# A change to a kernel

A Trainium2 kernel in raw Bass. Each change is traced through the code before it is run; then its result is given, and at the end why.

## The inputs

From the reference program:

~~~python
kernel_name = 'mk_hybrid_d1_jaxref_r4_156df9'
~~~

The reference program's inputs, by name, type and shape:

~~~text
L0_attn_a_x: float32 [2, 2048, 256]
L0_attn_a_Wq: float32 [16, 256, 16]
L0_attn_a_Wk: float32 [16, 256, 16]
L0_attn_a_Wv: float32 [16, 256, 16]
L0_attn_b_in_proj_w: float32 [8, 1024, 256]
L0_attn_b_conv_w: float32 [8, 512, 1, 4]
L0_attn_b_conv_b: float32 [8, 512]
L0_attn_b_out_proj_w: float32 [8, 256, 512]
L0_attn_b_router_w1: float32 [128, 256]
L0_attn_b_router_w2: float32 [8, 128]
L0_ffn_weight: float32 [256, 256]
~~~

## The kernel

This version passes the check below. Parts that the changes do not touch are left out, as marked.

~~~python
from contextlib import ExitStack
import numpy as np
import concourse.bass as bass
from concourse import mybir
F32 = mybir.dt.float32
F32R = mybir.dt.float32r
BF16 = mybir.dt.bfloat16
ALU = mybir.AluOpType
ACT = mybir.ActivationFunctionType
AX = mybir.AxisListType
P = 128
BATCH, SEQ, EMB = 2, 2048, 256
TOK = BATCH * SEQ
TILES = TOK // P
SBLK = TOK // 512
KC = EMB // P
HEADS, DH = 16, 16
GRP = 4
NGRP = HEADS // GRP
QBLK = SEQ // 512
# ... lines 21 to 26 left out
SPLIT_Q = (0, 0, 0, 1, 1, 2)
SPLIT_K = (0, 1, 2, 0, 1, 0)
QK_ROWS = DH * len(SPLIT_Q)
MAX_ROWS = 3 * GRP
S_ROWS = QK_ROWS + MAX_ROWS
# ... lines 32 to 37 left out
class Chain:
    def __init__(self, eng, sem, base=0):
        self.eng, self.sem, self.base, self.n = eng, sem, base, 0
    def __call__(self, ins):
        ins.then_inc(self.sem, 1)
        self.n += 1
        self.eng.wait_ge(self.sem, self.base + self.n)
def pipeline(eng, step):
    with eng.Fori(0, SBLK // 2 - 1) as h:
        for j in range(2):
            step(h * 2 + j, j, True, False)
    step(SBLK - 2, 0, False, False)
    step(SBLK - 1, 1, False, True)
class Norm:
    def __init__(self, env, name, sb, ps, used=None, per=1, outputs=None):
        sem = env["sem"]
        self.used, self.per = used, per
        self.env, self.res, self.outputs = env, env["res"], outputs
        self.stats = sb("stats", [P, 2, 4, 6])
        self.mean, self.var, self.tmp = (sb(n, [P, 2, 4]) for n in ("mean", "var", "tmp"))
        self.rstd, self.root, self.sq, self.scaled = (sb(n, [P, 2, 4]) for n in ("rstd", "root", "sq", "scaled"))
        self.eps, self.nhalf, self.threehalf, self.power = (sb("n_" + n, [P, 4]) for n in ("eps", "nhalf", "threehalf", "power"))
        self.xn = sb("xn", [P, 2, 4, EMB])
        if outputs is None:
# ... lines 62 to 70 stand in the diff
        return self.xt_lo[:, j] if self.outputs is None else self.outputs[1][:, :, bass.ds(i * 512, 512)]
    def constants(self, pool):
        for buf, value in ((self.eps, EPS), (self.nhalf, -0.5), (self.threehalf, 1.5), (self.power, -0.5)):
            pool.memset(buf[:], value).then_inc(self.set_s, 1)
        pool.wait_ge(self.set_s, 4)
    def root_of(self, pool, i, j):
        link = Chain(pool, self.root_chain_s, i * 6)
        y, sq, sc = self.root[:, j], self.sq[:, j], self.scaled[:, j]
        pool.wait_ge(self.var_ready_s, i + 1)
        link(pool.tensor_tensor(sc, self.var[:, j], self.eps[:], ALU.add))
        link(pool.tensor_tensor(y, sc, self.power[:], ALU.pow))
        link(pool.tensor_tensor(sq, y, y, ALU.mult))
        link(pool.tensor_tensor(sq, sq, sc, ALU.mult))
        link(pool.tensor_tensor(sq, sq, self.nhalf[:], ALU.mult))
        link(pool.tensor_tensor(sq, sq, self.threehalf[:], ALU.add))
        pool.tensor_tensor(self.rstd[:, j], y, sq, ALU.mult).then_inc(self.root_done_s, 1)
    def norm(self, dve, i, j):
        link = Chain(dve, self.var_chain_s, i * 6)
# ... lines 89 to 94 left out
        link(dve.tensor_tensor(mean, even, odd, ALU.add))
        link(dve.tensor_scalar(mean, mean, 0.5, None, ALU.mult))
        link(dve.tensor_tensor(tmp, even, odd, ALU.subtract))
        link(dve.scalar_tensor_tensor(out=tmp, in0=tmp, scalar=0.25, in1=tmp, op0=ALU.mult, op1=ALU.mult))
        link(dve.tensor_tensor(var, st[:, :, 2], st[:, :, 5], ALU.add))
        dve.scalar_tensor_tensor(out=var, in0=var, scalar=1.0 / EMB, in1=tmp, op0=ALU.mult, op1=ALU.add)\
           .then_inc(self.var_ready_s, 1)
    def apply(self, dve, i, j):
        dve.wait_ge(self.root_done_s, i + 1)
# ... lines 104 to 107 left out
        ins.then_inc(self.normed_s, 1)
    def turn(self, pe, i, j):
        pe.wait_ge(self.normed_s, i + 1)
        pe.wait_ge(self.low_done_s, i + 1)
        for c in range(KC):
            for t in range(4):
                ins = pe.transpose(self.ps_t[:, c, t * P:(t + 1) * P], self.xn[:, j, t, c * P:(c + 1) * P],
                                   self.env["ident"][:])
        ins.then_inc(self.transposed_s, 1)
    def high(self, act, i, j):
        act.wait_ge(self.transposed_s, i + 1 + 2)
        if self.used is not None:
            act.wait_ge(self.used, (i + 1) * self.per)
        act.activation(self.hi(i, j), self.ps_t[:], ACT.Copy).then_inc(self.high_done_s, 1)
    def low(self, dve, i, j):
        dve.wait_ge(self.high_done_s, i + 1)
        dve.tensor_tensor(self.lo(i, j), self.ps_t[:], self.hi(i, j).bitcast(F32), ALU.subtract)\
           .then_inc(self.low_done_s, 1)
    def wait_parts(self, pe, i):
        pe.wait_ge(self.low_done_s, i + 1 + 1)
def phase_project(nc, env, x, wq_t, wk_t, wv_t, qk_parts):
    with ExitStack() as ctx:
        def sb(name, shape, dt=F32):
            return ctx.enter_context(nc.sbuf_tensor("pj_" + name, shape, dt))
        def ps(name, shape):
            return ctx.enter_context(nc.psum_tensor("pj_" + name, shape, F32))
        def sem(name):
            return env["sem"]("pj_" + name)
# ... lines 136 to 145 left out
        projected, first_done, rest_done, mid_done, low_done = (
# ... lines 147 to 149 left out
        with nc.Block() as block:
            @block.sync
            def _(sp):
                for j in range(2):
                    sp.sem_inc(stored[j], 64)
# ... lines 155 to 160 left out
                def step(i, p, more, last):
                    for j in range(4):
                        dst = qk_parts[j // 2, :, (j % 2) * P:(j % 2 + 1) * P, bass.ds(i * 512, 512)]
                        sp.wait_ge(low_done, i * 4 + j + 1 + 4)
# ... lines 165 to 168 left out
            @block.scalar
            def _(act):
                act.sem_inc(v_done, 2)
                act.wait_ge(loaded_w, 48)
                act.activation(w_hi[:], w_raw[:], ACT.Copy).then_inc(w_hi_done, 1)
                norm.high(act, 0, 0)
                def step(i, p, more, last):
                    if not last:
                        norm.high(act, i + 1, 1 - p)
                    act.wait_ge(stored[p], (i - p) * 32 + 64)
                    for j in range(4):
                        act.wait_ge(projected, i * 6 + j + 1 + 12)
                        act.activation(part[:, p, j, 0], ps_p[:, j], ACT.Copy).then_inc(first_done, 1)
                    for j in range(2):
                        act.wait_ge(projected, i * 6 + j + 5 + 12)
                        act.activation(v_all[:, bass.ds(i * 4 + 2 * j, 2), :, :].rearrange("p a h d -> p (a h d)"),
                                       ps_p[:, 4 + j], ACT.Copy).then_inc(v_done, 1)
                    for j in range(4):
                        act.wait_ge(rest_done, i * 4 + j + 1 + 4)
                        act.activation(part[:, p, j, 1], rest[:, j], ACT.Copy).then_inc(mid_done, 1)
                pipeline(act, step)
            @block.gpsimd
            def _(pool):
                pool.sem_inc(low_done, 4)
# ... lines 193 to 195 left out
                def step(i, p, more, last):
                    if more:
                        norm.root_of(pool, i + 2, p)
                    for j in range(4):
                        pool.wait_ge(mid_done, i * 4 + j + 1)
                        pool.tensor_tensor(part[:, p, j, 2], rest[:, j], part[:, p, j, 1], ALU.subtract)\
                            .then_inc(low_done, 1)
                pipeline(pool, step)
            @block.vector
            def _(dve):
                dve.sem_inc(rest_done, 4)
# ... lines 207 to 214 left out
                def step(i, p, more, last):
                    if not last:
# ... lines 217 to 219 left out
                    for j in range(4):
                        dve.wait_ge(first_done, i * 4 + j + 1)
                        dve.wait_ge(low_done, i * 4 + j + 1)
# ... lines 223 to 226 left out
            @block.tensor
            def _(pe):
                pe.sem_inc(norm.transposed_s, 2)
                pe.sem_inc(norm.low_done_s, 1)
                pe.sem_inc(projected, 12)
                pe.wait_ge(loaded_c, env["const_dmas"] * 16)
                norm.turn(pe, 0, 0)
                pe.wait_ge(w_lo_done, 1)
                def step(i, p, more, last):
                    if not last:
                        norm.turn(pe, i + 1, 1 - p)
# ... lines 238 to 241 left out
                        n = 0
                        for c in range(KC):
                            cols = slice((j % 2) * P, (j % 2 + 1) * P)
                            for a, b in ((w_hi, hi), (w_hi, lo), (w_lo, hi)):
                                ins = pe.matmul(ps_p[:, j], a[:, j // 2, c, cols], b[:, c],
                                                start=(n == 0), stop=(n == 3 * KC - 1))
                                n += 1
                        ins.then_inc(projected, 1)
                    for j in range(2):
                        pe.wait_ge(v_done, i * 2 + j + 1)
                        for t in range(2):
                            n = 0
                            tok = slice((2 * j + t) * P, (2 * j + t + 1) * P)
                            for c in range(KC):
                                for a, b in ((hi, w_hi), (lo, w_hi), (hi, w_lo)):
                                    ins = pe.matmul(ps_p[:, 4 + j, t * EMB:(t + 1) * EMB], a[:, c, tok], b[:, 2, c],
                                                    start=(n == 0), stop=(n == 3 * KC - 1))
# ... lines 259 to 287 stand in the diff
        def sb(name, shape, dt=F32):
            return ctx.enter_context(nc.sbuf_tensor("at_" + name, shape, dt))
        sem = env["sem"]
        ident, identb, mask_q, mask_k = env["ident"], env["identb"], env["mask_q"], env["mask_k"]
        res, v_all = env["res"], env["v_all"]
        kb = [sb(f"k{b}", [S_ROWS, GRP, SEQ], BF16) for b in range(BATCH)]
        qb = [sb(f"q{b}", [S_ROWS, GRP, SEQ], BF16) for b in range(BATCH)]
        vb = [sb(f"v{b}", [P, KTILES, GRP, 32]) for b in range(BATCH)]
        probs = sb("probs", [P, 2, GRP, 512])
        o_t = sb("o_t", [P, 512])
        mx = sb("mx", [P, 4, GRP, QBLK])
        nm = sb("nm", [P, 4, GRP])
        nm_r = sb("nm_r", [P, 4, GRP])
# ... lines 301 to 325 stand in the diff
            @block.sync
            def _(sp):
                for b in range(BATCH):
                    sp.dma_start(kb[b][QK_ROWS:S_ROWS], max_rows).then_inc(rows_set, 16)
                def load(b, g):
                    for t, (buf, split) in enumerate(((qb[b], SPLIT_Q), (kb[b], SPLIT_K))):
                        for r, p in enumerate(split):
                            src = qk_parts[t, p, bass.ts(g, GRP * DH), b * SEQ:(b + 1) * SEQ]
                            sp.dma_start(buf[DH * r:DH * (r + 1)], src.rearrange("(j d) t -> d j t", d=DH))\
                              .then_inc(qk_loaded[b], 16)
                load(0, 0)
                load(1, 0)
                with sp.Fori(1, NGRP) as g:
                    for b in range(BATCH):
                        sp.wait_ge(valued, item_end(b, g))
                        load(b, g)
                sp.wait_ge(valued, item_end(0, NGRP))
                load(0, 0)
                sp.wait_ge(qk_loaded[0], (NGRP + 1) * QK_DMAS * 16)
            @block.gpsimd
            def _(pool):
                for b in range(BATCH):
                    pool.memset(vb[b][:, :, :, DH:], 1.0).then_inc(v_ones, 1)
                for g in steps(pool, NGRP):
                    for b in range(BATCH):
                        if not first(g):
                            pool.wait_ge(valued, item_end(b, g))
                        for t in range(KTILES):
                            ins = pool.tensor_copy(vb[b][:, t, :, 0:DH], v_all[:, b * KTILES + t, bass.ts(g, GRP), :])
                        ins.then_inc(v_copied[b], 1)
# ... lines 356 to 410 stand in the diff
                                pe.wait_ge(v_copied[b], g + 1)
# ... lines 412 to 418 stand in the diff
                                                probs[:, v % 2, h, 0:512 - j * P],
                                                start=(u == 0), stop=(u == 4 * q + 3))
# ... lines 421 to 503 stand in the diff
    with ExitStack() as ctx:
        def sb(n, shape, dt=F32):
            return ctx.enter_context(nc.sbuf_tensor(f"{name}_{n}", shape, dt))
        def ps(n, shape):
            return ctx.enter_context(nc.psum_tensor(f"{name}_{n}", shape, F32))
        def sem(n):
            return env["sem"](f"{name}_{n}")
        ident, ones, res = env["ident"], env["ones"], env["res"]
        w_raw = sb("w_raw", [P, KC, EMB])
        w_tern = sb("w_tern", [P, KC, EMB], F32R)
        below = sb("below", [P, KC, EMB])
        absum = sb("absum", [P, 1])
        scale, half, nhalf = sb("scale", [P, 1]), sb("half", [P, 1]), sb("nhalf", [P, 1])
        ps_f = ps("ps_f", [P, 4, EMB])
        ps_w = ps("ps_w", [P, 512])
        ps_a = ps("ps_a", [P, 4, EMB])
        loaded, summed, total, tern = sem("loaded"), sem("summed"), sem("total"), sem("tern")
        made, added, chain = sem("made"), sem("added"), sem("chain")
        turned, joined, stored = sem("turned"), sem("joined"), sem("stored")
        norm = Norm(env, name + "_n", sb, ps, made)
        with nc.Block() as block:
            @block.sync
            def _(sp):
                sp.dma_start(w_raw[:], w_t.rearrange("(c p) n -> p c n", p=P)).then_inc(loaded, 16)
                if out is not None:
# ... lines 529 to 533 left out
            @block.scalar
            def _(act):
                if untranspose:
                    for s in range(SBLK):
                        act.wait_ge(turned, s + 1)
                        act.activation(res[:, 4 * s:4 * s + 4, :], ps_a[:], ACT.Copy).then_inc(joined, 1)
                norm.high(act, 0, 0)
                def step(i, p, more, last):
                    if not last:
                        norm.high(act, i + 1, 1 - p)
                pipeline(act, step)
            @block.gpsimd
            def _(pool):
# ... lines 547 to 549 left out
                def step(i, p, more, last):
# ... lines 551 to 553 left out
            @block.vector
            def _(dve):
                dve.sem_inc(added, 1)
                link = Chain(dve, chain)
                dve.wait_ge(loaded, 16)
                link(dve.tensor_reduce(absum[:], w_raw[:], AX.XY, ALU.add, apply_absolute_value=True))
# ... lines 560 to 575 left out
                def step(i, p, more, last):
                    if not last:
# ... lines 578 to 580 left out
                    dve.wait_ge(made, i + 1 + 2)
                    r = res[:, bass.ds(i * 4, 4), :]
                    dve.scalar_tensor_tensor(out=r, in0=ps_f[:], scalar=scale[:, 0:1], in1=r,
                                             op0=ALU.mult, op1=ALU.add).then_inc(added, 1)
# ... lines 585 to 587 left out
            @block.tensor
            def _(pe):
                pe.sem_inc(norm.transposed_s, 2)
                pe.sem_inc(norm.low_done_s, 1)
                pe.sem_inc(made, 2)
                pe.wait_ge(summed, 1)
                pe.matmul(ps_w[:, 0:1], ones[:], half[:], start=True, stop=True).then_inc(total, 1)
                if untranspose:
                    for s in range(SBLK):
                        if s:
                            pe.wait_ge(joined, s)
                        for t in range(4):
                            for c in range(KC):
                                ins = pe.transpose(ps_a[:, t, c * P:(c + 1) * P],
                                                   transposed_block(res, s)[:, c, t * P:(t + 1) * P], ident[:])
                        ins.then_inc(turned, 1)
                norm.turn(pe, 0, 0)
                pe.wait_ge(tern, 1)
                def step(i, p, more, last):
                    if not last:
                        norm.turn(pe, i + 1, 1 - p)
# ... lines 609 to 617 left out
                    ins.then_inc(made, 1)
                pipeline(pe, step)
def phase_router(nc, env, w1_t, w2_t, comb_t):
    with ExitStack() as ctx:
        def sb(n, shape, dt=F32):
            return ctx.enter_context(nc.sbuf_tensor("rt_" + n, shape, dt))
        def ps(n, shape):
            return ctx.enter_context(nc.psum_tensor("rt_" + n, shape, F32))
        def sem(n):
            return env["sem"]("rt_" + n)
        ident, res, ht_hi, ht_lo = env["ident"], env["res"], env["ht_hi"], env["ht_lo"]
# ... lines 629 to 651 left out
        moved, turned, kept = sem("moved"), sem("turned"), sem("kept")
        chain, stored, idx_done = sem("chain"), sem("stored"), sem("idx")
        with nc.Block() as block:
            @block.sync
            def _(sp):
# ... lines 657 to 663 left out
            @block.gpsimd
            def _(pool):
                pool.iota(idx[:], pattern=[[0, TILES], [1, EXPERTS]], base=0, channel_multiplier=0,
# ... lines 667 to 670 left out
                def step(i, p, more, last):
                    if more:
                        norm.root_of(pool, i + 2, p)
                    pool.wait_ge(turned, i + 1)
                    pool.tensor_copy(res_cur[:, p], res[:, bass.ds(i * 4, 4), :]).then_inc(moved, 1)
                pipeline(pool, step)
            @block.scalar
            def _(act):
                act.sem_inc(silu_done, 1)
                act.sem_inc(kept, 1)
                act.wait_ge(loaded, 32)
                act.activation(w1_hi[:], w1_raw[:], ACT.Copy).then_inc(w1_hi_done, 1)
                norm.high(act, 0, 0)
                def step(i, p, more, last):
                    if not last:
# ... lines 686 to 689 left out
                    act.wait_ge(turned, i + 1 + 2)
                    act.activation(transposed_block(res, i), ps_b[:], ACT.Copy).then_inc(kept, 1)
                pipeline(act, step)
                act.wait_ge(shifted, 1)
                act.activation(ex[:], cand[:], ACT.Exp).then_inc(exp_done, 1)
            @block.vector
            def _(dve):
                link = Chain(dve, chain)
# ... lines 698 to 703 left out
                def step(i, p, more, last):
                    if not last:
# ... lines 706 to 714 left out
                def pick(out, top):
                    link(dve.tensor_reduce(top[:], lg[:], AX.X, ALU.max))
                    link(dve.tensor_tensor(out[:], lg[:], wide(top), ALU.not_equal))
                    link(dve.scalar_tensor_tensor(out=out[:], in0=out[:], scalar=float(EXPERTS), in1=idx[:],
                                                  op0=ALU.mult, op1=ALU.add))
                    link(dve.tensor_reduce(m2[:], out[:], AX.X, ALU.min))
                    link(dve.tensor_tensor(out[:], out[:], wide(m2), ALU.is_equal))
                link(dve.tensor_copy(lg[:], ps_l[:]))
                link(dve.tensor_reduce(m1[:], lg[:], AX.X, ALU.max))
# ... lines 724 to 726 left out
                link(dve.scalar_tensor_tensor(out=lg[:], in0=pick1[:], scalar=NEG, in1=lg[:],
                                              op0=ALU.mult, op1=ALU.add))
                pick(pick2, m1)
                link(dve.tensor_tensor(pick1[:], pick1[:], pick2[:], ALU.add))
                dve.wait_ge(exp_done, 1)
                link(dve.tensor_tensor(ex[:], ex[:], pick1[:], ALU.mult))
                link(dve.tensor_reduce(m1[:], ex[:], AX.X, ALU.add))
# ... lines 734 to 737 left out
            @block.tensor
            def _(pe):
                pe.sem_inc(norm.transposed_s, 2)
                pe.sem_inc(norm.low_done_s, 1)
                pe.sem_inc(logit, 2)
                pe.sem_inc(turned, 2)
                norm.turn(pe, 0, 0)
                pe.wait_ge(w1_lo_done, 1)
                def step(i, p, more, last):
                    if not last:
                        norm.turn(pe, i + 1, 1 - p)
# ... lines 749 to 759 left out
                    for t in range(4):
                        for c in range(KC):
                            ins = pe.transpose(ps_b[:, c, t * P:(t + 1) * P], res_cur[:, p, t, c * P:(c + 1) * P],
                                               ident[:])
                    ins.then_inc(turned, 1)
# ... lines 765 to 771 left out
                for half in range(2):
                    ins = pe.transpose(ps_c[:, half], ex[:, half * 16:(half + 1) * 16, :]
                                       .rearrange("p a e -> p (a e)"), ident[:])
                ins.then_inc(comb_turned, 1)
def phase_mixture(nc, env, win_t, conv_w, conv_b, wout_t, comb_t, keep_hist):
    with ExitStack() as ctx:
        def sb(n, shape, dt=F32):
            return ctx.enter_context(nc.sbuf_tensor("mx_" + n, shape, dt))
        def ps(n, shape):
            return ctx.enter_context(nc.psum_tensor("mx_" + n, shape, F32))
        def sem(n):
            return env["sem"]("mx_" + n)
# ... lines 784 to 802 left out
        ps_x, ps_z = ps("ps_x", [P, 2, 512]), ps("ps_z", [P, 2, 512])
        ps_o = ps("ps_o", [P, 2, KC, 512])
# ... lines 805 to 807 left out
        def w_out(buf, par, ch, half):
            at = WIN + ch * EMB + half * P
# ... lines 810 to 817 left out
        def walk(eng, pair):
            for par in range(2):
                e = pair * 2 + par
# ... lines 821 to 825 left out
        with nc.Block() as block:
            @block.sync
            def _(sp):
# ... lines 829 to 836 left out
                def turn(pair, last):
                    for par, e, s, j, n, prev in walk(sp, pair):
                        if isinstance(s, int) and s == 0:
                            sp.wait_ge(w_lo_done, (e + 1) * CCH)
                            load_weights(EXPERTS - 1 if last and par else e + 1)
# ... lines 842 to 846 left out
                with sp.Fori(0, EXPERTS // 2 - 1) as pair:
                    turn(pair, False)
                turn(EXPERTS // 2 - 1, True)
            @block.tensor
            def _(pe):
                pe.sem_inc(o_made, ACT_BUFS)
                def gated_in(par, e, s, j, n, c):
                    k = n * CCH + c
                    if s is not None and c == 0:
                        pe.wait_ge(w_lo_done, (e + 1) * CCH)
                    tok = bass.ds(s * 512, 512)
                    for out, made, freed, col in ((ps_x, x_made, x_copied, INNER), (ps_z, z_made, gated, 0)):
# ... lines 859 to 865 left out
                        ins.then_inc(made, 1)
                def project_out(par, j, n, c):
# ... lines 868 to 871 left out
                    for half in range(KC):
                        hi, lo = (w_out(w, par, c, half) for w in (w_hi, w_lo))
                        for i, (a, b) in enumerate(((hi, act_hi), (hi, act_lo), (lo, act_hi))):
                            ins = pe.matmul(ps_o[:, j, half], a, b[:, c], start=(c == 0 and i == 0),
                                            stop=(c == CCH - 1 and i == 2))
                    ins.then_inc(o_made, 1)
                with pe.Fori(0, EXPERTS // 2) as pair:
                    for par, e, s, j, n, prev in walk(pe, pair):
                        for c in range(CCH):
# ... lines 881 to 883 left out
                            elif prev is not None:
                                project_out(prev, 1 - j, n - 1, c + 1)
                    for c in range(1, CCH):
                        project_out(1, 1, (pair + 1) * 2 * SBLK - 1, c)
            @block.scalar
            def _(act):
                act.sem_inc(x_copied, 2)
                act.sem_inc(gated, 2)
                act.sem_inc(silu_done, 2)
                act.wait_ge(w_loaded, 32)
                act.activation(w_hi[:, 0], w_raw[:], ACT.Copy).then_inc(w_hi_done, CCH)
# ... lines 895 to 899 left out
                def cut(n, c):
# ... lines 901 to 903 left out
                    act.activation(act_hi[:, c], act_x[:, c % 2], ACT.Copy).then_inc(hi_done, 1)
                with act.Fori(0, EXPERTS // 2) as pair:
                    for par, e, s, j, n, prev in walk(act, pair):
                        for c in range(CCH):
# ... lines 908 to 910 left out
                            act.activation(xin[:, c, HIST:], ps_x[:, c % 2], ACT.Copy).then_inc(x_copied, 1)
# ... lines 912 to 916 left out
                            elif prev is not None:
                                silu(n - 1, CCH - 1)
                            if isinstance(s, int) and s == 1:
# ... lines 920 to 923 left out
                                act.activation(w_hi[:, 1 - par, at], w_raw[:, at], ACT.Copy).then_inc(w_hi_done, 1)
                            if c > 1:
                                cut(n, c - 2)
                            elif prev is not None:
                                cut(n - 1, c + 2)
                    last = (pair + 1) * 2 * SBLK - 1
                    cut(last, CCH - 2)
                    silu(last, CCH - 1)
                    cut(last, CCH - 1)
            @block.vector
            def _(dve):
                dve.sem_inc(hist_done, CCH)
                dve.sem_inc(mul_done, 2)
                dve.sem_inc(weighted, 2)
# ... lines 938 to 941 left out
                def convolve(e, s, j, n, c):
# ... lines 943 to 950 left out
                    dve.tensor_scalar(out, xin[:, c, 0:512], w(0), bias, ALU.mult, ALU.add).then_inc(tap, 1)
                    for i in range(1, TAPS):
                        dve.wait_ge(tap, k * TAPS + i)
                        dve.scalar_tensor_tensor(out=out, in0=xin[:, c, i:i + 512], scalar=w(i), in1=out,
                                                 op0=ALU.mult, op1=ALU.add).then_inc(tap, 1)
# ... lines 956 to 962 left out
                def weigh(j, n):
                    dve.wait_ge(o_made, (n + 1) * CCH + ACT_BUFS)
                    dve.wait_ge(added, n + 1)
                    dve.tensor_tensor(part[:], ps_o[:, j], comb[:, j].unsqueeze(1).to_broadcast([P, KC, 512]),
                                      ALU.mult).then_inc(weighted, 1)
                with dve.Fori(0, EXPERTS // 2) as pair:
                    for par, e, s, j, n, prev in walk(dve, pair):
                        for c in range(CCH):
# ... lines 971 to 973 left out
                            elif prev is not None:
                                multiply(n - 1, CCH - 1)
                            if c == CCH - 1 and prev is not None:
                                dve.wait_ge(comb_loaded[1 - j], (n + j) * 8)
                                weigh(1 - j, n - 1)
                    last = (pair + 1) * 2 * SBLK - 1
                    multiply(last, CCH - 1)
                    dve.wait_ge(comb_loaded[1], (last + 1) * 8)
                    weigh(1, last)
            @block.gpsimd
            def _(pool):
                pool.sem_inc(lo_done, 2)
                pool.sem_inc(added, 1)
# ... lines 987 to 996 left out
                def accumulate(s, n):
                    pool.wait_ge(weighted, n + 1 + 2)
                    r = res[:, bass.ds(s * 4, 4), :].rearrange("p t d -> p (t d)")
                    pool.tensor_tensor(r, r, part[:].rearrange("p c q -> p (c q)"), ALU.add).then_inc(added, 1)
                for piece in range(CCH):
                    cut_weights(0, 0, piece)
                with pool.Fori(0, EXPERTS // 2) as pair:
                    for par, e, s, j, n, prev in walk(pool, pair):
                        for c in range(CCH):
# ... lines 1006 to 1009 left out
                            elif prev is not None:
                                low(n - 1, c + 2)
                        if prev is not None:
# ... lines 1013 to 1016 left out
                    last = (pair + 1) * 2 * SBLK - 1
                    low(last, CCH - 2)
                    low(last, CCH - 1)
                    accumulate(SBLK - 1, last)
def transformer(nc, x, wq_t, wk_t, wv_t, win_t, conv_w, conv_b, wout_t, w1_t, w2_t, wf_t,
                identity, identity_b, mask_q, mask_k, max_rows, ones, keep_hist, out):
    qk_parts = nc.dram_tensor("qk_parts", [2, 3, EMB, TOK], BF16, kind="Internal").ap()
    comb_t = nc.dram_tensor("comb_t", [TILES, EXPERTS, P], F32, kind="Internal").ap()
    with ExitStack() as ctx:
        def keep(name, shape, dt=F32):
            return ctx.enter_context(nc.sbuf_tensor("sb_" + name, shape, dt))
        env = {"sem": lambda name: ctx.enter_context(nc.semaphore(name))}
        consts = {"ident": (identity, F32, P), "ones": (ones, F32, P), "identb": (identity_b, BF16, P),
                  "mask_q": (mask_q, BF16, P), "mask_k": (mask_k, BF16, P)}
        for name, (_, dt, n) in consts.items():
# ... lines 1032 to 1034 left out
        with nc.Block() as block:
            @block.sync
            def _(sp):
                for name, (src, _, _) in consts.items():
                    sp.dma_start(env[name][:], src).then_inc(env["const_loaded"], 16)
                sp.wait_ge(env["const_loaded"], len(consts) * 16)
        with ExitStack() as attention:
            env["v_all"] = attention.enter_context(nc.sbuf_tensor("v_all", [P, TILES, HEADS, DH], F32))
# ... lines 1043 to 1045 left out
        with ExitStack() as mixture:
            env["ht_hi"] = mixture.enter_context(nc.sbuf_tensor("ht_hi", [P, KC, TOK], F32R))
            env["ht_lo"] = mixture.enter_context(nc.sbuf_tensor("ht_lo", [P, KC, TOK], F32R))
# ... lines 1049 to 1051 left out
def kernel(L0_attn_a_x, L0_attn_a_Wq, L0_attn_a_Wk, L0_attn_a_Wv, L0_attn_b_in_proj_w, L0_attn_b_conv_w,
# ... lines 1053 to 1064 left out
    rows = np.zeros((3, GRP, GRP, SEQ), np.float32)
    for h in range(GRP):
        rows[:, h, h] = 1.0
    keep_hist = np.ones((P, SBLK), np.float32)
    keep_hist[:, SBLK // BATCH - 1::SBLK // BATCH] = 0.0
    arrays = {
# ... lines 1071 to 1075 left out
        "mask_q": (NEG * above).astype(bf16), "mask_k": (NEG * above.T).astype(bf16),
        "max_rows": rows.reshape(MAX_ROWS, GRP, SEQ).astype(bf16), "ones": np.ones((P, P), np.float32),
# ... lines 1078 to 1080 left out
    args = {n: nc.dram_tensor(n, a.shape, mybir.dt.from_np(a.dtype), kind="ExternalInput").ap() for n, a in arrays.items()}
    out = nc.dram_tensor("out", (BATCH, SEQ, EMB), F32, kind="ExternalOutput").ap()
    transformer(nc, **args, out=out)
    return run_bass_kernel_spmd(nc, [arrays], core_ids=[0]).results[0]["out"]
~~~

## The check

Each version is built for the chip and then run in the instruction-level simulator with its race detector on. The run must end, and the outputs must be finite and agree with the reference within bounds. A version can fail by a data race, a semaphore race, a deadlock, NaN or inf, wrong values, a read of memory that it has not written, or a refusal by the build. The simulator fills memory that was never written with NaN and refuses most reads of bytes that still belong to an earlier tile. The race detector takes semaphore waits and drains, with what follows from them, as order. Queue order serves between TensorE's matmuls and transposes, except in the row-tile case below; on another engine it does not order a compute instruction's write after an earlier compute instruction's read, whatever the distance. It also counts as data races, when nothing orders them, two engines on one PSUM bank and 32-partition quadrant, reads included; two matmuls from different row tiles of one tiling mode into one bank and quadrant; and two Pool instructions in which different Q7 cores both read or both write the same 16 partitions, the cores being counted from each operand's start partition. A wait on an engine's compute instruction covers its earlier compute instructions. Most reads of SBUF or PSUM bytes last written under another tensor's name are refused, padding included.

## Change 1, to the kernel above

~~~diff
--- before.py
+++ after.py
@@ -62,9 +62,10 @@
             self.xt_hi = sb("xt_hi", [P, 2, KC, 512], F32R)
             self.xt_lo = sb("xt_lo", [P, 2, KC, 512], F32R)
         self.ps_t = ps("ps_t", [P, KC, 512])
-        for n in ("var_chain", "var_ready", "root_chain", "root_done", "normed", "transposed", "high_done",
-                  "low_done", "set"):
-            setattr(self, n + "_s", sem(f"{name}_{n}"))
+        self.var_chain_s, self.var_ready_s = sem(name + "_var_chain"), sem(name + "_var_ready")
+        self.root_chain_s, self.root_done_s = sem(name + "_root_chain"), sem(name + "_root_done")
+        self.normed_s, self.transposed_s = sem(name + "_normed"), sem(name + "_transposed")
+        self.high_done_s, self.low_done_s, self.set_s = sem(name + "_high"), sem(name + "_low"), sem(name + "_set")
     def hi(self, i, j):
         return self.xt_hi[:, j] if self.outputs is None else self.outputs[0][:, :, bass.ds(i * 512, 512)]
     def lo(self, i, j):
@@ -259,29 +260,54 @@
                                     n += 1
                         ins.then_inc(projected, 1)
                 pipeline(pe, step)
+LEAD = 18
+def attention_blocks():
+    return [(b, q) for b in range(BATCH) for q in range(QBLK)]
+def max_stream():
+    out = []
+    for b, q in attention_blocks():
+        block = [("max", b, q, qt, pair, ch) for qt in range(4) for pair in range(GRP // 2) for ch in range(q + 1)]
+        out += [(step, step is block[-1]) for step in block]
+    return out
+def with_lifts(steps_of_max, pending=None):
+    out, wait = [], 0
+    for step, last in steps_of_max:
+        out.append(step)
+        if pending:
+            wait += 1
+            if wait == 2:
+                out.append(("lift",) + pending)
+                pending = None
+        if last:
+            out.append(("negate",) + step[1:3])
+            pending, wait = step[1:3], 0
+    assert pending is None
+    return out
+def attention_prologue():
+    return with_lifts(max_stream()[:2 * LEAD])
 def attention_order():
-    blocks = [(b, q) for b in range(BATCH) for q in range(QBLK)]
+    stream = max_stream()
+    stream = with_lifts(stream[2 * LEAD:] + stream[:2 * LEAD])
+    ahead = []
+    for step in stream:
+        if step[0] == "max" and (not ahead or sum(e[0] == "max" for e in ahead[-1]) == 2):
+            ahead.append([])
+        ahead[-1].append(step)
+    tiles = [(b, q, u) for b, q in attention_blocks() for u in range(4 * (q + 1))]
     order = []
-    for kb, (b, q) in enumerate(blocks):
-        units = 4 * (q + 1)
-        nb, nq = blocks[(kb + 1) % len(blocks)]
-        maxes = [("max", nb, nq, qt, pair, ch) for qt in range(4) for pair in range(GRP // 2) for ch in range(nq + 1)]
-        slots = GRP * units
-        done = 0
-        for u in range(units):
-            for h in range(GRP):
-                order.append(("score", b, q, u, h))
-                upto = min(len(maxes), -(-len(maxes) * (u * GRP + h + 1) // (slots - 3)))
-                order += maxes[done:upto]
-                done = upto
-            if u == 1 and kb:
-                order.append(("turn",) + blocks[kb - 1])
-            if u == units - 1:
-                order.append(("lift", nb, nq))
-            if u:
-                order.append(("value", b, q, u - 1, 0))
-        order.append(("value", b, q, units - 1, 0))
-    order.append(("turn",) + blocks[-1])
+    for x, (b, q, u) in enumerate(tiles):
+        mine = ahead[x]
+        cut = 1
+        order += [("score", b, q, u, 0), ("score", b, q, u, 1)] + mine[:cut]
+        if x:
+            order.append(("value",) + tiles[x - 1])
+        order += [("score", b, q, u, 2), ("score", b, q, u, 3)]
+        if x and tiles[x - 1][:2] != tiles[x][:2]:
+            order.append(("copy",) + tiles[x - 1][:2])
+        if x > 1 and tiles[x - 2][:2] != tiles[x - 1][:2]:
+            order.append(("turn",) + tiles[x - 2][:2])
+        order += mine[cut:]
+    order += [("value",) + tiles[-1], ("copy",) + tiles[-1][:2], ("turn",) + tiles[-1][:2]]
     return order
 def phase_attention(nc, env, qk_parts, max_rows):
     with ExitStack() as ctx:
@@ -301,25 +327,30 @@
         nm3 = sb("nm3", [P, 4, 3, GRP], BF16)
         rden = sb("rden", [P, 4, GRP])
         gain = sb("gain", [P, 4, GRP, DH])
-        ps_s = ctx.enter_context(nc.psum_tensor("at_ps_s", [P, 2, 512], F32))
+        S_BANKS = 3
+        ps_s = ctx.enter_context(nc.psum_tensor("at_ps_s", [P, S_BANKS, 512], F32))
         ps_m = ctx.enter_context(nc.psum_tensor("at_ps_m", [P, 2, 2, 512], F32))
         ps_o = ctx.enter_context(nc.psum_tensor("at_ps_o", [P, 512], F32))
-        ps_x = ctx.enter_context(nc.psum_tensor("at_ps_x", [P, 512], F32))
-        ps_xb = ps_x[:, 0:256].bitcast(BF16)
-        order = attention_order()
+        prologue, order = attention_prologue(), attention_order()
         kinds = [o[0] for o in order]
-        n_score, n_max = kinds.count("score"), kinds.count("max")
-        n_value, n_block = kinds.count("value"), BATCH * QBLK
-        prologue = [("max", 0, 0, qt, pair, 0) for qt in range(4) for pair in range(GRP // 2)] + [("lift", 0, 0)]
-        n_pro = len(prologue) - 1
+        n_score, n_value, n_block = kinds.count("score"), kinds.count("value"), BATCH * QBLK
+        SLOT_KINDS = ("max", "lift", "turn")
+        n_pro = sum(o[0] in SLOT_KINDS for o in prologue)
+        pro_lifts = sum(o[0] == "lift" for o in prologue)
+        n_slot = sum(k in SLOT_KINDS for k in kinds)
+        assert n_pro % 2 == 0 and n_slot % 2 == 0 and n_score % GRP == 0 and n_value % 2 == 0
         qk_loaded = [sem(f"at_qk_loaded{b}") for b in range(BATCH)]
         v_copied = [sem(f"at_v_copied{b}") for b in range(BATCH)]
         rows_set, v_ones = sem("at_rows_set"), sem("at_v_ones")
         scored, exped, valued = sem("at_scored"), sem("at_exped"), sem("at_valued")
-        maxed, max_used = sem("at_maxed"), sem("at_max_used")
-        nm_ready, lifted, lift_done, lift_chain = sem("at_nm_ready"), sem("at_lifted"), sem("at_lift_done"), sem("at_lift_chain")
-        o_copied, turned, turn_chain = sem("at_o_copied"), sem("at_turned"), sem("at_turn_chain")
+        slot_made, slot_read = sem("at_slot_made"), sem("at_slot_read")
+        nm_ready, lift_chain = sem("at_nm_ready"), sem("at_lift_chain")
+        o_copied, turn_chain = sem("at_o_copied"), sem("at_turn_chain")
         QK_DMAS = 2 * len(SPLIT_Q)
+        slot_b = [ps_m[:, k, 0, 0:256].bitcast(BF16) for k in range(2)]
+        def tiles_through(b, q):
+            blocks = attention_blocks()
+            return sum(4 * (x[1] + 1) for x in blocks[:blocks.index((b, q)) + 1])
         def item_end(b, g):
             return g * n_value - (BATCH - 1 - b) * (n_value // BATCH)
         with nc.Block() as block:
@@ -356,55 +387,59 @@
             @block.tensor
             def _(pe):
                 pe.wait_ge(rows_set, BATCH * 16)
-                def max_step(step, m, g, fresh):
+                def max_step(step, slot, g, ahead):
                     _, b, q, qt, pair, ch = step
                     if (qt, pair, ch) == (0, 0, 0) and q == 0:
-                        pe.wait_ge(qk_loaded[b], (g + (1 if fresh or b else 2)) * QK_DMAS * 16)
-                    if m >= 2:
-                        pe.wait_ge(max_used, m - 1 if fresh else n_pro + g * n_max + m - 1)
+                        pe.wait_ge(qk_loaded[b], (g + 1 + ahead) * QK_DMAS * 16)
                     diag = ch == q
                     width = (qt + 1) * P if diag else 512
                     rows = q * 512 + qt * P
                     for i in range(2):
                         h = 2 * pair + i
-                        ins = pe.matmul(ps_m[:, m % 2, i, 0:width], qb[b][0:QK_ROWS, h, rows:rows + P],
+                        ins = pe.matmul(ps_m[:, slot, i, 0:width], qb[b][0:QK_ROWS, h, rows:rows + P],
                                         kb[b][0:QK_ROWS, h, ch * 512:ch * 512 + width], start=True, stop=not diag)
                         if diag:
-                            ins = pe.matmul(ps_m[:, m % 2, i, width - P:width], identb[:], mask_q[:],
+                            ins = pe.matmul(ps_m[:, slot, i, width - P:width], identb[:], mask_q[:],
                                             start=False, stop=True)
-                    ins.then_inc(maxed, 1)
-                def lift(n, base):
-                    pe.wait_ge(nm_ready, base + n + 1)
+                    ins.then_inc(slot_made, 1)
+                def lift(slot, n):
+                    pe.wait_ge(nm_ready, n + 1)
                     for qt in range(4):
-                        ins = pe.transpose(ps_xb[QK_ROWS:S_ROWS, qt * P:(qt + 1) * P],
+                        ins = pe.transpose(slot_b[slot][QK_ROWS:S_ROWS, qt * P:(qt + 1) * P],
                                            nm3[:, qt].rearrange("p a h -> p (a h)"), identb[:])
-                    ins.then_inc(lifted, 1)
-                for m, step in enumerate(prologue[:-1]):
-                    max_step(step, m, 0, True)
-                lift(0, 0)
+                    ins.then_inc(slot_made, 1)
+                pe.sem_inc(exped, 2)
+                k = n_lift = 0
+                for step in prologue:
+                    if step[0] in SLOT_KINDS and k >= 2:
+                        pe.wait_ge(slot_read, k - 1)
+                    if step[0] == "max":
+                        max_step(step, k % 2, 0, 0)
+                    elif step[0] == "lift":
+                        lift(k % 2, n_lift)
+                        n_lift += 1
+                    k += step[0] in SLOT_KINDS
                 with pe.Fori(0, NGRP) as g:
-                    s = m = v = n_lift = n_turn = 0
+                    s = k = v = n_lift = n_turn = 0
                     for step in order:
                         kind, b, q = step[:3]
+                        if kind in SLOT_KINDS:
+                            pe.wait_ge(slot_read, g * n_slot + n_pro + k - 1)
                         if kind == "score":
                             u, h = step[3:]
-                            if u == 0 and h == 0:
-                                pe.wait_ge(lift_done, g * n_block + n_lift + 1)
-                            if s >= 2:
-                                pe.wait_ge(exped, g * n_score + s - 1)
+                            pe.wait_ge(exped, g * n_score + max(s, min(s + 1, 2)))
                             j = max(u - 4 * q, 0)
                             diag = u >= 4 * q
                             width = 512 - j * P
                             q0 = q * 512 + j * P
-                            ins = pe.matmul(ps_s[:, s % 2, 0:width], kb[b][0:S_ROWS, h, u * P:(u + 1) * P],
+                            ins = pe.matmul(ps_s[:, s % S_BANKS, 0:width], kb[b][0:S_ROWS, h, u * P:(u + 1) * P],
                                             qb[b][0:S_ROWS, h, q0:q0 + width], start=True, stop=not diag)
                             if diag:
-                                ins = pe.matmul(ps_s[:, s % 2, 0:P], identb[:], mask_k[:], start=False, stop=True)
+                                ins = pe.matmul(ps_s[:, s % S_BANKS, 0:P], identb[:], mask_k[:], start=False, stop=True)
                             ins.then_inc(scored, 1)
                             s += 1
                         elif kind == "max":
-                            max_step(step, m, g, False)
-                            m += 1
+                            max_step(step, k % 2, g, 1 if b == 0 else 0)
                         elif kind == "value":
                             u = step[3]
                             if u == 0 and q == 0:
@@ -412,7 +447,7 @@
                                 pe.wait_ge(v_ones, BATCH)
                             if u == 0 and (b or q):
                                 pe.wait_ge(o_copied, g * n_block + b * QBLK + q)
-                            pe.wait_ge(exped, g * n_score + GRP * (v + 1))
+                            pe.wait_ge(exped, g * n_score + GRP * (v + 1) + 2)
                             j = max(u - 4 * q, 0)
                             for h in range(GRP):
                                 ins = pe.matmul(ps_o[32 * h:32 * h + 32, j * P:512], vb[b][:, u, h, :],
@@ -421,83 +456,100 @@
                             ins.then_inc(valued, 1)
                             v += 1
                         elif kind == "lift":
-                            lift(n_lift, g * n_block + 1)
+                            lift(k % 2, g * n_block + pro_lifts + n_lift)
                             n_lift += 1
-                        else:
+                        elif kind == "turn":
                             pe.wait_ge(o_copied, g * n_block + n_turn + 1)
-                            pe.wait_ge(lift_done, g * n_block + n_lift + 1)
                             for qt in range(4):
-                                ins = pe.transpose(ps_x[:, qt * P:(qt + 1) * P], o_t[:, qt * P:(qt + 1) * P], ident[:])
-                            ins.then_inc(turned, 1)
+                                ins = pe.transpose(ps_m[:, k % 2, 0, qt * P:(qt + 1) * P],
+                                                   o_t[:, qt * P:(qt + 1) * P], ident[:])
+                            ins.then_inc(slot_made, 1)
                             n_turn += 1
+                        k += kind in SLOT_KINDS
             @block.scalar
             def _(act):
                 with act.Fori(0, NGRP) as g:
-                    s = v = n = 0
-                    for kind, b, q, u, h in [o for o in order if o[0] in ("score", "value")]:
+                    s = n = k = 0
+                    turn_slot = 0
+                    for step in order:
+                        kind, b, q = step[:3]
                         if kind == "score":
+                            u, h = step[3:]
                             act.wait_ge(scored, g * n_score + s + 1)
                             unit = s // GRP
                             if unit >= 2 and h == 0:
                                 act.wait_ge(valued, g * n_value + unit - 1)
                             width = 512 - max(u - 4 * q, 0) * P
-                            act.activation(probs[:, unit % 2, h, 0:width], ps_s[:, s % 2, 0:width], ACT.Exp,
+                            act.activation(probs[:, unit % 2, h, 0:width], ps_s[:, s % S_BANKS, 0:width], ACT.Exp,
                                            scale=SCORE_SCALE).then_inc(exped, 1)
                             s += 1
-                        else:
-                            v += 1
-                            if u == 4 * q + 3:
-                                act.wait_ge(valued, g * n_value + v)
-                                if n:
-                                    act.wait_ge(turned, g * n_block + n)
-                                act.activation(o_t[:], ps_o[:], ACT.Copy).then_inc(o_copied, 1)
-                                n += 1
+                        elif kind == "copy":
+                            act.wait_ge(valued, g * n_value + tiles_through(b, q))
+                            if n:
+                                act.wait_ge(slot_made, g * n_slot + n_pro + turn_slot)
+                            act.activation(o_t[:], ps_o[:], ACT.Copy).then_inc(o_copied, 1)
+                            n += 1
+                        k += kind in SLOT_KINDS
+                        if kind == "turn":
+                            turn_slot = k
             @block.vector
             def _(dve):
-                def max_step(step, m, base):
+                def max_step(step, slot, made):
                     _, b, q, qt, pair, ch = step
-                    dve.wait_ge(maxed, base + m + 1)
+                    dve.wait_ge(slot_made, made + 1)
                     width = (qt + 1) * P if ch == q else 512
-                    dve.tensor_reduce(mx[:, qt, 2 * pair:2 * pair + 2, ch], ps_m[:, m % 2, :, 0:width],
-                                      AX.X, ALU.max).then_inc(max_used, 1)
-                def lift(b, q, count, chain_base, max_base):
-                    link = Chain(dve, lift_chain, chain_base)
-                    dve.wait_ge(max_used, max_base)
+                    dve.tensor_reduce(mx[:, qt, 2 * pair:2 * pair + 2, ch], ps_m[:, slot, :, 0:width],
+                                      AX.X, ALU.max).then_inc(slot_read, 1)
+                def negate(q, n, made):
+                    link = Chain(dve, lift_chain, n * 4)
+                    dve.wait_ge(slot_read, made)
                     link(dve.tensor_reduce(nm[:], mx[:, :, :, 0:q + 1], AX.X, ALU.max, negate=True))
                     link(dve.tensor_copy(nm3[:, :, 0], nm[:]))
                     link(dve.tensor_tensor(nm_r[:], nm[:], nm3[:, :, 0], ALU.subtract))
                     link(dve.tensor_copy(nm3[:, :, 1], nm_r[:]))
                     dve.tensor_tensor(nm3[:, :, 2], nm_r[:], nm3[:, :, 1], ALU.subtract).then_inc(nm_ready, 1)
-                    dve.wait_ge(lifted, count + 1)
+                def place(b, q, slot, made):
+                    dve.wait_ge(slot_made, made + 1)
                     for h in range(GRP):
                         ins = dve.tensor_copy(qb[b][QK_ROWS:S_ROWS, h, q * 512:(q + 1) * 512],
-                                              ps_xb[QK_ROWS:S_ROWS, :])
-                    ins.then_inc(lift_done, 1)
-                for m, step in enumerate(prologue[:-1]):
-                    max_step(step, m, 0)
-                lift(0, 0, 0, 0, n_pro)
+                                              slot_b[slot][QK_ROWS:S_ROWS, :])
+                    ins.then_inc(slot_read, 1)
+                k = n = 0
+                for step in prologue:
+                    kind, b, q = step[:3]
+                    if kind == "max":
+                        max_step(step, k % 2, k)
+                    elif kind == "negate":
+                        negate(q, n, k)
+                        n += 1
+                    elif kind == "lift":
+                        place(b, q, k % 2, k)
+                    k += kind in SLOT_KINDS
                 with dve.Fori(0, NGRP) as g:
-                    m = n_lift = n_turn = 0
+                    k = n_lift = n_turn = 0
                     for step in order:
                         kind, b, q = step[:3]
+                        made = g * n_slot + n_pro + k
                         if kind == "max":
-                            max_step(step, m, g * n_max + n_pro)
-                            m += 1
+                            max_step(step, k % 2, made)
+                        elif kind == "negate":
+                            negate(q, g * n_block + pro_lifts + n_lift, made)
+                            n_lift += 1
                         elif kind == "lift":
-                            count = g * n_block + 1 + n_lift
-                            lift(b, q, count, count * 4, g * n_max + n_pro + m)
-                            n_lift += 1
+                            place(b, q, k % 2, made)
                         elif kind == "turn":
-                            dve.wait_ge(turned, g * n_block + n_turn + 1)
-                            link = Chain(dve, turn_chain, (g * n_block + n_turn) * 3)
-                            o = ps_x[:].rearrange("p (t h d) -> p t h d", t=4, h=GRP)
+                            dve.wait_ge(slot_made, made + 1)
+                            link = Chain(dve, turn_chain, (g * n_block + n_turn) * 2)
+                            o = ps_m[:, k % 2, 0].rearrange("p (t h d) -> p t h d", t=4, h=GRP)
                             link(dve.reciprocal(rden[:], o[:, :, :, DH]))
                             link(dve.tensor_tensor(gain[:], o[:, :, :, 0:DH],
                                                    rden[:].unsqueeze(3).to_broadcast([P, 4, GRP, DH]), ALU.mult))
                             tile0 = b * KTILES + q * 4
                             r = res[:, tile0:tile0 + 4, bass.ts(g, GRP * DH)]
-                            link(dve.tensor_tensor(r, r, gain[:].rearrange("p t h d -> p t (h d)"), ALU.add))
+                            dve.tensor_tensor(r, r, gain[:].rearrange("p t h d -> p t (h d)"), ALU.add)\
+                                .then_inc(slot_read, 1)
                             n_turn += 1
+                        k += kind in SLOT_KINDS
 def transposed_block(res, s):
     return res[:, bass.ts(s, 4), :].rearrange("p t d -> p (t d)").rearrange("p (c q) -> p c q", c=KC)
 def phase_ffn(nc, env, name, w_t, untranspose, out=None):
~~~

### Trace

1. The hunks, in order.
- `Norm`: the same nine semaphores, created by name.
- Schedule: new `max_stream`, `with_lifts`, prologue and order; new kinds `negate` and `copy`.
- Allocation: `ps_s` grows to 3 banks and `ps_x` goes. `slot_b` views `ps_m`. `slot_made` and `slot_read` replace `maxed`, `max_used`, `lifted`, `lift_done` and `turned`.
- PE: max and lift use slot `k % 2`, `exped` is seeded with 2, scores use bank `s % 3`, both `lift_done` waits go.
- The value wait on `exped` gains 2.
- The turn writes `ps_m[:, k % 2, 0]`; ACT gets the `copy` step; DVE's lift splits into `negate` and `place`; the turn chain has 2 links.

2. Counts. A block has 8(q+1) maxes: 8, 16, 24, 32, so 160 for both batches. The prologue takes 36: blocks (0,0), (0,1) and 12 of (0,2), with two negates and two lifts. So `n_pro` = 38 and `pro_lifts` = 2, with nothing pending. The loop holds 160 maxes, 8 lifts and 8 turns, so `n_slot` = 176. `ahead` has 80 groups for 80 tiles, `n_score` = 320, `n_value` = 80. Every assert holds, and slot parity carries from prologue to loop. All nine `Norm` attributes that the methods use are still set.

3. PSUM space and operands. 3 + 4 + 1 = 8 banks, which is what the Trainium skill, PSUM — Partial Sum Buffer, gives per partition. Each slot of `ps_m` is two whole banks. The bf16 lift transpose writes unit-step runs of 128 elements at byte offsets 0, 256, 512, 768, the aligned even runs that the page requires. `place` reads partitions 96:108, columns 0:512 of `slot_b`, all written under `at_ps_m` by those four transposes. The turn reads only within the 512 fp32 columns written by its own four transposes. Each max opens its own bank `i` with `start=True`, and the mask matmul adds onto columns just written. All contraction operands start at partition 0, so no second row tile appears.

4. Score banks. Does score s overwrite a bank before its Exp ends? The wait is `exped >= g*320 + max(s, min(s+1, 2))` and `exped` is 2 plus the finished Exps. For s ≥ 3 this means s−2 Exps, which includes Exp s−3, the last reader of bank `s % 3`. At the trip edge, scores 317, 318, 319 use banks 2, 0, 1. s=0 needs g·320−1 Exps, which includes 318. s=1 and s=2 need all g·320. At g=0 the seed meets values 1, 2, 2. ACT's increments follow `scored`, which PE raises after the seed, so the seed always comes first. The value wait `GRP*(v+1) + 2` is four Exps per tile plus the seed.

5. Slot handshake. PE waits `slot_read >= g*176 + 38 + k − 1` before slot k, so the slot two back, with the same parity, has been read. At g=0, k=0 this is 37, prologue slot 36. At g=3, k=175 it is 740 of 742. DVE waits `slot_made >= made + 1`. Each kind increments each semaphore once: the reduce, the last `place` copy, the turn's final add, which follows both linked reads of `o`. Only PE raises `slot_made` and only DVE raises `slot_read`.

6. The removed `lift_done` wait. Is `qb[b][96:108]` written before the block's first score reads it? A lift at slot L is covered once PE has passed slot L+2, whose wait is L+1.
- (0,0), (0,1), g=0: prologue slots 10 and 27, well before 38.
- (0,2): maxes in groups 0–5, lift in group 6, scores from tile 12.
- (0,3): groups 6–21, lift last in group 22, scores from tile 24. Tile 23 issues a max at L+1 through `mine[:cut]` and a max at L+2 through `mine[cut:]`, after its scores. That second wait covers `place` just before tile 24.
- (1,0), (1,1), (1,2): lifts in groups 26, 34, 46, scores from tiles 40, 44, 52.
- (1,3): groups 46–61, lift in group 62, scores from tile 64; tile 63 supplies two maxes as above.
- (0,0), (0,1) of the next trip: lifts in groups 66 and 74.

Two blocks have no margin, yet both are ordered. In the other direction, `place` waits on its lift's `slot_made`, which covers all earlier score reads of those columns.

7. `negate` and its neighbours. It waits `slot_read >= made`, the block's last reduce, before reading `mx[..., 0:q+1]`. The next reduce writes `mx` after the first `link` has waited for that read. `nm3` is rewritten only after the previous `place` waited for the lift that read it. The same `slot_read` wait covers the previous negate's unlinked last instruction. Chain bases run n·4 with n = 0, 1 and then `g*8 + 2 + n_lift`; PE's `nm_ready` wait uses the same numbering, and each negate precedes its lift in both streams.

8. `o_t`, `ps_o`, `probs`. Copies fall at tiles 4, 12, 24, 40, 44, 52, 64 and the end; turns one tile later. A copy waits `valued >= g*80 + tiles_through`, for example 4 for (0,0), and value 3 is issued in tile 4. For n ≥ 1 it waits `slot_made >= base + turn_slot`, the previous turn's index plus one. For n=0 at g ≥ 1, `valued` comes from a matmul issued after the last turn, and a wait covers earlier PE instructions. The next block's first value waits `o_copied`; at a trip start the final turn has already waited for it. Exps of units 0 and 1 wait on `scored`, raised after the last value that read `probs`.

9. The shortened turn chain. The next turn's write of `gain` follows its linked reciprocal, and that wait covers the earlier add. Bases step by 2 with two links. The final add has no wait inside the block; what `nc.Block()` does at exit is not printed.

10. Loads and deadlock. `load(0, g+1)` waits `valued >= (g+1)*80 − 40`; batch 0's maxes end in group 21 and its scores in tile 39, before value 39. Group 62 waits `(g+2)*192`, at most 960 = 5·192, met by the extra `load(0, 0)`. Batch 1 waits `(g+1)*192` in group 22, loaded after `valued >= g*80`. The DMAs write rows 0:96 and `place` rows 96:108. Exp of unit x needs value x−2, issued in tile x−1. Value x−1 needs Exps whose scores precede it. A turn at tile x+1 needs the copy that ACT runs after tile x's Exps. No wait points forward.

11. Weighing. No fault was found in the printed lines. The riskiest new access is the first score of blocks (0,3) and (1,3) reading the rows that `place` writes. It is closed by `pe.wait_ge(slot_read, g * n_slot + n_pro + k - 1)` on the second max of tiles 23 and 63. What remains open is the builder's handling of the `slot_b` view and the block exit. The version is expected to pass.

Verdict before the run: it passes the check (chance of passing: 85 in 100).

### Result

The version passed the check.

## Why change 1 passed

A near version deadlocked:

~~~text
DeadlockException: Deadlock detected!
simulate(): machine quiescent with 8 timeline(s) still parked — deadlock:
  Core 0: PE waits for ACT, ACT waits for PE.
  The program has branches, so an instruction said to be still to come may never run.
  Core 0: PE is stuck at I-1929 (RegisterAlu, just before kernel.py:453): at_o_copied (Sem137) is 0 and must be >= 1. ACT I-4769 (Activation, kernel.py:490) would add 1, but comes 3 instructions after I-4763, where ACT is stuck; 7 more instructions would add to it.
[cut]
~~~

From that version to this one:

~~~diff
--- before.py
+++ after.py
@@ -303,8 +303,8 @@
             order.append(("value",) + tiles[x - 1])
         order += [("score", b, q, u, 2), ("score", b, q, u, 3)]
-        if x >= 2 and tiles[x - 2][:2] != tiles[x - 1][:2]:
-            order.append(("copy",) + tiles[x - 2][:2])
-        if x >= 3 and tiles[x - 3][:2] != tiles[x - 2][:2]:
-            order.append(("turn",) + tiles[x - 3][:2])
+        if x and tiles[x - 1][:2] != tiles[x][:2]:
+            order.append(("copy",) + tiles[x - 1][:2])
+        if x > 1 and tiles[x - 2][:2] != tiles[x - 1][:2]:
+            order.append(("turn",) + tiles[x - 2][:2])
         order += mine[cut:]
     order += [("value",) + tiles[-1], ("copy",) + tiles[-1][:2], ("turn",) + tiles[-1][:2]]
~~~

The rule comes from the code: each engine walks `order` in sequence, so a wait may need only increments that the other engine reaches without further progress from the waiter. The deciding case is `pe.wait_ge(o_copied, g * n_block + b * QBLK + q)` before a block's first value.

Tile 4 opens block (0,1), and its value is issued in tile 5, after scores 0 and 1. The line `if x and tiles[x - 1][:2] != tiles[x][:2]:` puts the copy of (0,0) in tile 4, behind that tile's four scores. ACT reaches it with `scored` at 20 and `valued` at 4, both raised by tile 4, so `o_copied` can be 1 before PE needs it.

The near version tests `tiles[x - 2]` and moves this copy to tile 5, behind scores 2 and 3. PE stops at the value wait after 22 scores. ACT must first run the Exp that waits for `scored >= 23`, likely where I-4763 stands. The message fits: at_o_copied is 0 and must be >= 1, and I-4769 lies after the point where ACT is stuck. The 7 further adders are likely the other copies of the 8 per trip. The turn's wait on the same value falls later, in tile 6. Neither version was run on a chip.

The trace in hindsight. Step 8 held the deciding fact: the first copy falls at tile 4 and needs only value 3, issued in tile 4. Step 10 closed with "No wait points forward" after testing the turn's need for the copy. It did not test the earlier `o_copied` wait of the next block's first value, where the near version hung. That wait holds: the copy stands in tile 4 and the value in tile 5. Step 9 rested on the unprinted exit of `nc.Block()`. The pass settles that doubt and the `slot_b` view for the build and the simulator only.

To carry over. When a schedule list shared by several engines is reordered, take every wait on a semaphore, not only the last, and place its increment in the producer's sequence. Check that nothing ahead of that increment needs an instruction that the waiting engine issues after its wait.
